# A change to a kernel

A Trainium2 kernel in raw Bass. Each change is traced through the code before it is run; then its result is given, and at the end why.

## The inputs

From the reference program:

~~~python
kernel_name = 'mk_gnn_preln_d4_gnn_r8_8a9d0d'
~~~

The reference program's inputs, by name, type and shape:

~~~text
x: float32 [6250, 128]
src: int32 [106250]
dst: int32 [106250]
edge_attr_128: float32 [106250, 128]
L0_gnn_g_token: float32 [1, 128]
L0_gnn_Wg_in_w: float32 [128, 128]
L0_gnn_Wg_in_b: float32 [128]
L0_gnn_ln1_g: float32 [128]
L0_gnn_ln1_b: float32 [128]
L0_gnn_eps: float32 []
L0_gnn_msg_w: float32 [128, 128]
L0_gnn_msg_b: float32 [128]
L0_gnn_lin_w: float32 [128, 128]
L0_gnn_lin_b: float32 [128]
L0_gnn_ln2_g: float32 [128]
L0_gnn_ln2_b: float32 [128]
L0_gnn_Wq: float32 [128, 64]
L0_gnn_Wk: float32 [128, 64]
L0_gnn_Wphi: float32 [64]
L0_gnn_Wy_w: float32 [128, 128]
L0_gnn_Wy_b: float32 [128]
L0_gnn_We_w: float32 [64, 128]
L0_gnn_We_b: float32 [128]
L0_gnn_ln3_g: float32 [128]
L0_gnn_ln3_b: float32 [128]
L0_gnn_ffn_w1: float32 [128, 256]
L0_gnn_ffn_b1: float32 [256]
L0_gnn_ffn_w2: float32 [256, 128]
L0_gnn_ffn_b2: float32 [128]
L1_gnn_u: float32 [64, 128]
L1_gnn_W0: float32 [128, 384]
L1_gnn_b0: float32 [128]
L1_gnn_W1: float32 [128, 128]
L1_gnn_b1: float32 [128]
L1_gnn_W2: float32 [128, 128]
L1_gnn_b2: float32 [128]
L1_gnn_g0: float32 [128]
L1_gnn_bt0: float32 [128]
L1_gnn_g1: float32 [128]
L1_gnn_bt1: float32 [128]
L1_gnn_g2: float32 [128]
L1_gnn_bt2: float32 [128]
L2_gnn_W_self: float32 [128, 128]
L2_gnn_W_inter: float32 [128, 128]
L3_gnn_W_msg: float32 [128, 128]
L3_gnn_b_msg: float32 [128]
L3_gnn_w_ih: float32 [384, 128]
L3_gnn_w_hh: float32 [384, 128]
L3_gnn_b_ih: float32 [384]
L3_gnn_b_hh: float32 [384]
L3_gnn_ln_gamma: float32 [128]
L3_gnn_ln_beta: float32 [128]
~~~

## The kernel

This version passes the check below. Parts that the changes do not touch are left out, as marked.

~~~python
import math
from contextlib import ExitStack
import concourse.bass as bass
from concourse import mybir
F32 = mybir.dt.float32
I32 = mybir.dt.int32
BF16 = mybir.dt.bfloat16
ALU = mybir.AluOpType
ACT = mybir.ActivationFunctionType
AX = mybir.AxisListType
P = 128
D = 128
N = 6250
E = 106250
NB = -(-N // P)
NP = NB * P
LAST = N - (NB - 1) * P
GB = 7
NG = NB // GB
GW = GB * P
EJ = E // P
ER = E - EJ * P
EC = EJ + 1
BT = 10
RING = 2 * BT
CHUNKS = -(-(E // P + NB) // RING) * RING
TURNS = CHUNKS // RING
BATCHES = CHUNKS // BT
# ... lines 29 to 31 left out
ATTN = 64
HID = 256
PAY = D + 3
ROW = D + PAY
KY = ATTN + D
# ... lines 37 to 41 left out
ADEEP = 3
LOW = -1.0e30
FAR = 1.0e6
CONST = {}
# ... lines 46 to 48 left out
    CONST[_n] = (_c, _w)
    _c += _w
CONST_W = _c
WEIGHTS = {}
# ... lines 53 to 60 left out
WEIGHTS_W = _c
ROWS = {}
# ... lines 63 to 67 left out
ROWS_W = _c
def gnn_kernel(nc, x, src, dst, src_c, dst_c, edge_attr, chunk_numbers, const, weights, rows, out):
    ctx = ExitStack()
    with ctx:
        def sb(name, shape, dt=F32):
            return ctx.enter_context(nc.sbuf_tensor(name, shape, dt))
        def sem(name):
            return ctx.enter_context(nc.semaphore(name))
# ... lines 76 to 78 left out
        xn_table = dram("xn_table", (NP, D))
        ky_table = dram("ky_table", (NP, KY))
        h2_table = dram("h2_table", (NP, D))
        h3_table = dram("h3_table", (NP, D))
        cst = sb("cst", [P, CONST_W])
        wts = sb("wts", [P, WEIGHTS_W])
        rws = sb("rws", [P, ROWS_W])
        big = sb("big", [P, 2 * NP])
        att = sb("att", [P, NB * SW])
        hst = sb("hst", [P, NB, D])
        qst = sb("qst", [P, NB, ATTN])
        ring = sb("ring", [P, RING, ROW])
        oh_f = sb("onehots", [P, 2 * (BT * P + 64)])
# ... lines 92 to 99 stand in the diff
        blk_s = sb("blk_s", [1, BATCHES * BSTRIDE], I32)
        blk_d = sb("blk_d", [1, (EJ // BT + 1) * BSTRIDE], I32)
        wide = sb("wide", [1, 1], I32)
# ... lines 103 to 109 stand in the diff
        pos = zpr[:, :, :, :].rearrange("p a b c -> p (a b c)")[:, 0:EC]
        sc = sb("sc", [P, BT])
        wexp = sb("wexp", [P, BT])
        mrun = sb("mrun", [P, 1])
        mb = sb("mb", [P, 3 * ADEEP])
# ... lines 115 to 118 left out
        bns = sb("bns", [P, 14 * 6])
        mv = sb("mv", [P, GB, 2])
        col = sb("col", [P, 32])
        cnt = sb("cnt", [P, NB])
# ... lines 123 to 125 left out
        tm1 = sb("tm1", [P, NB])
# ... lines 127 to 132 left out
        def c_(n, lo=0, hi=None):
            a, w = CONST[n]
            return cst[:, a + lo:a + (w if hi is None else hi)]
        def w_(n, lo=0, hi=None):
# ... lines 137 to 143 left out
        def along(v, w):
            return v.unsqueeze(2).to_broadcast([P, v.shape[1], w])
        HALVES = ((0, 4), (4, GB))
        def cols(v, q):
            return v[:, HALVES[q][0] * P:HALVES[q][1] * P]
        def c3(v, q):
            return cols(v, q).rearrange("p (b d) -> p b d", d=P)
        def at(t, q):
            lo, hi_ = HALVES[q]
# ... lines 153 to 158 stand in the diff
        xgrp = kyt[:, :, :].rearrange("p a b -> p (a b)")[:, 0:GW]
        q_f = qst[:, :, :].rearrange("p a b -> p (a b)")
        early = [q_f[:, i * GW:(i + 1) * GW] for i in range(3)]
        def g3(v):
            return v.rearrange("p (b d) -> p b d", b=GB)
        xn1 = big[:, 0:NP].rearrange("p (b d) -> p b d", d=D)
        agg = big[:, NP:2 * NP].rearrange("p (b d) -> p b d", d=D)
        acc_a = big[:, 0:NB * AGW].rearrange("p (b d) -> p b d", d=AGW)
        acc_p = big[:, 0:(NB + 1) * SW].rearrange("p (b d) -> p b d", d=SW)
        att3 = att[:, :].rearrange("p (b d) -> p b d", d=SW)
        xs = att[:, 0:NP].rearrange("p (b d) -> p b d", d=D)
        h_f = hst[:, :, :].rearrange("p b d -> p (b d)")
# ... lines 171 to 178 stand in the diff
        assert 7 * EC <= NP
        keyp = hi
        lob = big[:, o + 5 * EC:o + 5 * EC + 7 * P].rearrange("p (g e) -> p g e", e=P)
        behind = big[:, NB * AGW:NB * AGW + BT * (D + 2 * ATTN + 1)].rearrange("p (k d) -> p k d", k=BT)
        arows = [ring[:, 0:BT, :], ring[:, BT:RING, :], behind]
        ky_f = kyt[:, :, :].rearrange("p a b -> p (a b)")
# ... lines 185 to 189 left out
        chunks = onehotT[:, 0:CHUNKS]
        ge = oh_f[0:NB, 0:CHUNKS]
        one_e = oh_f[:, CHUNKS:CHUNKS + EC]
# ... lines 193 to 195 left out
        psC = ps[:, 3072:4096]
        psT = ps[:, 1024:1024 + BT * 64].bitcast(BF16)
        MCOL = 7 * 512
# ... lines 199 to 211 stand in the diff
                 "n2_o0 n2_r0 n2_ub n2_ubc "
                 "bn_ac bn_bias bn_w l1_mm l1_relu n3_o n3_T n3_hs n3_st "
                 "n4_in n4_m n4_T n4_Tc n4_mm n4_h n4_st n4_sum n4_mean n4_meanc "
                 "n5_s n5_sT n5_sTc n5_m n5_msg n5_T n5_Tc n5_rz n5_rza n5_nn n5_npre n5_n n5_hn n5_hnT n5_out n5_st "
                 "s_var s_std s_root s_rooted s_idx s_hold s_ps s_free").split()
        S = {n: sem(n) for n in names}
        s_pay = [sem(f"s_pay{i}") for i in range(2)]
        s_oh = [sem(f"s_oh{i}") for i in range(2)]
        s_row = [sem(f"s_row{i}") for i in range(ADEEP * BT)]
# ... lines 221 to 224 left out
        def opened(eng, names_, by=2):
            for n in names_:
                eng.sem_inc(S[n], by)
        class Chain:
# ... lines 229 to 235 left out
            def loop(self, turn, per):
                self.turn, self.per, self.first = turn, per, self.n
            def end(self, turns):
                assert self.n - self.first == self.per, (self.n - self.first, self.per)
                self.turn = None
                self.n = self.first + self.per * turns
        block = ctx.enter_context(nc.Block())
        def hold(eng):
            eng.sem_inc(S["s_hold"], 1)
        SCAT_TURNS = EJ // RING
# ... lines 246 to 250 left out
        def row_base(slot, n):
            if slot >= RING:
                uses = -(-(PADS - (slot - RING)) // BT) + (0 if n < 2 else len(range(2, BATCHES, ADEEP)))
            else:
                uses = columns_done(slot)
                uses += TURNS * (n > 0)
                uses += len(range(slot // BT, BATCHES, ADEEP)) * (n > 1)
                uses += columns_done(slot) * (n > 2)
            return 16 * uses
        PS0 = [0, CHUNKS, 2 * CHUNKS, 2 * CHUNKS + EC]
        def free(eng, n, bt, deep=2):
# ... lines 262 to 267 stand in the diff
            opened(sp, SP_OPEN, 16)
# ... lines 269 to 279 stand in the diff
                sp.dma_start(ring[:, h * BT:(h + 1) * BT, D:2 * D], ea[:, h * BT:(h + 1) * BT, :])\
                    .then_inc(s_pay[h], 16)
            with sp.Fori(1, SCAT_TURNS) as turn:
                for h in range(2):
                    for k in range(BT):
                        sp.wait_ge(s_row[h * BT + k], turn * 16)
                    sp.dma_start(ring[:, h * BT:(h + 1) * BT, D:2 * D],
                                 ea[:, bass.ds(turn * RING + h * BT, BT), :]).then_inc(s_pay[h], 16)
            for k in range(BT):
                sp.wait_ge(s_row[k], SCAT_TURNS * 16)
            sp.dma_start(ring[:, 0:BT, D:2 * D], ea[:, SCAT_TURNS * RING:EJ, :]).then_inc(s_pay[0], 16)
            sp.wait_ge(s_row[BT], SCAT_TURNS * 16)
            sp.dma_start(ring[0:ER, BT, D:2 * D], edge_attr[EJ * P:E, :]).then_inc(s_pay[1], 16)
            xt = xn_table.rearrange("(b p) d -> p b d", p=P)
            sp.wait_ge(S["xn1_ready"], NG)
            sp.dma_start(xt, xn1).then_inc(S["xn1_stored"], 16)
# ... lines 296 to 298 left out
            with sp.Fori(0, TURNS) as turn:
                for h in range(2):
                    free(sp, 0, turn * 2 + h)
                    sp.dma_start(ring[:, h * BT:(h + 1) * BT, D:ROW],
                                 pl[:, bass.ds(turn * RING + h * BT, BT), :]).then_inc(s_pay[h], 16)
            kt = ky_table.rearrange("(b p) d -> p b d", p=P)
            with sp.Fori(0, NG) as t:
                sp.wait_ge(S["n1_ky"], t * 2 + 4)
                sp.dma_start(kt[:, bass.ds(t * GB, GB), :], kyt[:, :, :]).then_inc(S["ky_stored"], 16)
            with sp.Fori(0, NG) as t:
                sp.wait_ge(S["zeroed"], 2)
# ... lines 310 to 319 left out
                sp.wait_ge(S["n5_out"], t * 2 + 4)
                sp.dma_start(out[:, bass.ds(t * GB, GB), :], g3(temps[7])).then_inc(S["n5_st"], 16)
# ... lines 322 to 329 stand in the diff
                    to = ring[:, k, 0:width] if k < RING else arows[2][:, k - RING, 0:width]
                    pool.indirect_dma_start(
# ... lines 332 to 346 stand in the diff
                    pool.wait_ge(S["s_ps"], PS0[n] + RING + EC)
                    with pool.Fori(0, EC) as c:
                        pool.wait_ge(S["f_done"], c + (1 + EC * (n - 2)))
                        hold(pool)
                        pool.tensor_copy(idx[:, 0:1], idx_d[:, bass.ds(c, 1)]).then_inc(S["f_idx"], 1)
                        pool.wait_ge(S["f_idx"], c + (1 + EC * (n - 2)))
                        hold(pool)
# ... lines 354 to 363 stand in the diff
                    pool.wait_ge(s_row[RING + i % BT], 16 * (i // BT))
                pool.indirect_dma_start(
                    out=payload, out_offset=bass.IndirectOffsetOnAxis(ap=padidx[:, i:i + 1], axis=0),
                    in_=padrow[:, :], in_offset=None, bounds_check=SLOTS - 1, oob_is_err=False)\
                    .then_inc(s_row[RING + i % BT], 16)
            pool.wait_ge(S["pos_ready"], 1)
            def scatter(turn, h, first=False):
                lot = slice(h * BT, (h + 1) * BT)
                pool.wait_ge(s_pay[h], turn * 16 + 16)
# ... lines 373 to 377 left out
                pool.tensor_copy(sidx[:, lot], pos[:, bass.ds(turn * RING + h * BT, BT)])\
                    .then_inc(S["s_idx"], 1)
                pool.wait_ge(S["s_idx"], turn * 2 + h + 1)
                hold(pool)
                for k in range(h * BT, (h + 1) * BT):
                    pool.indirect_dma_start(
                        out=payload, out_offset=bass.IndirectOffsetOnAxis(ap=sidx[:, k:k + 1], axis=0),
                        in_=ring[:, k, D:ROW], in_offset=None).then_inc(s_row[k], 16)
# ... lines 386 to 390 left out
            pool.wait_ge(s_pay[0], SCAT_TURNS * 16 + 16)
            pool.wait_ge(s_pay[1], SCAT_TURNS * 16 + 16)
            j = SCAT_TURNS * RING
            pool.tensor_copy(ring[:, 0:BT + 1, 2 * D + 1:ROW], ends[:, j:j + BT + 1, :])
            pool.tensor_copy(sidx[:, 0:BT + 1], pos[:, j:j + BT + 1]).then_inc(S["s_idx"], 2)
            pool.wait_ge(S["s_idx"], 2 * SCAT_TURNS + 2)
            for k in range(BT + 1):
                n = P if k < BT else ER
                pool.indirect_dma_start(
                    out=payload, out_offset=bass.IndirectOffsetOnAxis(ap=sidx[0:n, k:k + 1], axis=0),
                    in_=ring[0:n, k, D:ROW], in_offset=None).then_inc(s_row[k], 16)
# ... lines 402 to 423 stand in the diff
            pool.wait_ge(S["n4_st"], 16)
            pool.wait_ge(S["zeroed"], 4)
            by_dst(3, h3_table)
        @block.vector
        def _(dve):
            chain = Chain(dve, dve_step)
            v = nc.vector
            def bucket():
                dve.wait_ge(s_keys, 32)
                chain(v.tensor_scalar(hi_i, key_i, 7, None, ALU.arith_shift_right))
                chain(v.tensor_scalar(lo_i, key_i, P - 1, None, ALU.bitwise_and))
                v.tensor_copy(ends[:, :, 0], lo_i)
# ... lines 436 to 447 stand in the diff
                chain(v.tensor_scalar(chint[0:NB, 1:2], chint[0:NB, 0:1], 7, None, ALU.arith_shift_right))
                chain(v.tensor_scalar(chcol[0:NB, 0:1], chint[0:NB, 1:2], 1.0, None, ALU.max))
                v.tensor_scalar(chb[0:NB, :], c_("ones")[0:NB, :], chcol[0:NB, 0:1], float(P), ALU.mult, ALU.mult)\
                    .then_inc(S["k_counts"], 1)
                dve.wait_ge(S["k_sums"], 2)
                chain(v.tensor_scalar(tm1[:, :], psC[:, 64:64 + NB], 1.0, None, ALU.subtract))
# ... lines 454 to 458 left out
                chain(v.tensor_tensor(cnt[:, :], tt[:, :], endt[:, :], ALU.is_ge))
                chain(v.scalar_tensor_tensor(padidx[:, 0:NB], cnt[:, :], FAR, tt[:, :], ALU.mult, ALU.add))
                chain(v.tensor_scalar(chcol[:, 2:3], endt[:, NB - 1:NB], c_("part"), None, ALU.add))
                v.tensor_scalar(padidx[:, NB:NB + TAILS], chunks[:, 0:TAILS], float(P), chcol[:, 2:3],
                                ALU.mult, ALU.add).then_inc(S["pad_ready"], 1)
                dve.wait_ge(S["k_sums"], 3)
# ... lines 465 to 478 stand in the diff
                for k in range(n):
                    ins = v.bn_stats(bns[:, (lo + k) * 6:(lo + k) * 6 + 6], x3[:, k, :])
                chain(ins)
                hold(dve)
                for k in range(n):
                    ins = v.bn_aggr(mv[:, lo + k, :], bns[:, (lo + k) * 6:(lo + k) * 6 + 6])
# ... lines 485 to 501 left out
            def by_dst_chunks():
                G = -(-EC // P)
# ... lines 504 to 509 stand in the diff
                chain(v.memset(st[:, 0:16], 0.0))
                for at, op in ((0, ALU.min), (1, ALU.max)):
# ... lines 512 to 514 left out
                sti = rootv[:, 0:16].bitcast(I32)
# ... lines 516 to 520 left out
                v.tensor_tensor(lob, over(c_("ones"), G), along(st[:, 0:G], P), ALU.mult).then_inc(S["d_keys"], 1)
                dve.wait_ge(S["d_turned"], 2)
# ... lines 523 to 528 left out
                v.tensor_scalar(wide[:, :], st[0:1, 26:27], 2.0, None, ALU.is_ge).then_inc(S["d_wide"], 1)
            regs = [dve.alloc_register(f"dve_blk{k}") for k in range(BT)]
            def blocks(table, bt, count=BT):
                dve.load(regs[:count], table[0:1, bass.ds(bt * BSTRIDE, count)])
                return [dve.snap(r, min_val=0, max_val=NB - 1) for r in regs[:count]]
            def by_dst(n):
# ... lines 535 to 554 left out
                with dve.If_ne(w, 0):
                    v.memset(big[:, 0:(NB + 1) * SW], 0.0).then_inc(S["f_zero"], 1)
                    dve.wait_ge(S["f_zero"], n - 1)
                    with dve.Fori(0, EC) as c:
                        with dve.Fori(0, NB) as b:
                            i = c * NB + b
                            v.tensor_tensor(st[:, 1:2], key_d[:, bass.ds(c, 1)], low_d[:, bass.ds(c, 1)], ALU.add)\
                                .then_inc(S["f_step"], 1)
                            dve.wait_ge(S["f_step"], i * 2 + (1 + 2 * NB * EC * (n - 2)))
                            v.tensor_tensor(st[:, 0:1], st[:, 1:2], c_("starts")[:, bass.ds(b, 1)], ALU.subtract)\
                                .then_inc(S["f_step"], 1)
                            dve.wait_ge(S["f_step"], i * 2 + (2 + 2 * NB * EC * (n - 2)))
                            v.tensor_scalar(onehot[:, 0, :], c_("iota", 0, P), st[:, 0:1], None, ALU.is_equal)\
                                .then_inc(S["f_hot"], 1)
                            dve.wait_ge(S["f_ps"], i + (1 + NB * EC * (n - 2)))
                            a = acc_p[:, bass.ds(b, 1), :].rearrange("p a d -> p (a d)")
                            v.tensor_tensor(a, a, ps[:, 0:SW], ALU.add).then_inc(S["f_add"], 1)
                            dve.wait_ge(S["f_add"], i + (1 + NB * EC * (n - 2)))
                        v.memset(st[:, 2:3], 0.0).then_inc(S["f_done"], 1)
                v.memset(st[:, 3:4], 0.0).then_inc(S["added"], 1)
            opened(dve, DVE_OPEN)
# ... lines 576 to 589 stand in the diff
                norm(t, hg, g3(early[0]))
                chain(v.tensor_scalar(hg, g3(early[0]), 0.0, None, ALU.max))
            chain.end(NG)
            v.reduce_sum(early[2][:, 0:D], hst[:, :, :].rearrange("p b d -> p d b"), AX.X).then_inc(S["g_in"], 1)
            dve.wait_ge(S["g_out"], 1)
            chain(v.scalar_tensor_tensor(col[:, 0:1], psC[:, 0:1], 1.0 / N, w_("g_token"), ALU.mult, ALU.add))
            v.tensor_scalar(chb[:, :], c_("ones"), col[:, 0:1], None, ALU.mult).then_inc(S["g_in"], 1)
            dve.wait_ge(S["g_out"], 2)
            chain(v.tensor_tensor(early[2][:, 0:D], psC[:, 64:64 + D], r_("Wg_b"), ALU.add))
            chain(v.tensor_tensor(hst[:, :, :], hst[:, :, :], over(early[2][:, 0:D], NB), ALU.add))
            with dve.Fori(0, NG) as t:
# ... lines 601 to 604 left out
                v.tensor_tensor(xg, g3(early[1]), over(r_("ln1_b"), GB), ALU.add).then_inc(S["xn1_ready"], 1)
# ... lines 606 to 610 left out
            dve.sem_inc(S["s_free"], BANKS)
            with dve.Fori(0, TURNS) as turn:
                chain.loop(turn, 2 * BT + 2)
                for h in range(2):
                    bt = turn * 2 + h
                    lot = slice(h * BT, (h + 1) * BT)
                    dve.wait_ge(s_pay[h], turn * 16 + 16 + 16 * (SCAT_TURNS + 1))
                    chain(v.tensor_copy(meta_s[:, bass.ds(bt * BT, BT), :], ring[:, lot, 2 * D + 1:ROW]))
                    free(dve, 0, bt)
                    v.tensor_tensor(onehot[:, lot, :], over(c_("iota", 0, P), BT),
                                    along(meta_s[:, bass.ds(bt * BT, BT), 0], P), ALU.is_equal).then_inc(s_oh[h], 1)
# ... lines 622 to 632 left out
            dve.wait_ge(S["s_free"], BANKS + CHUNKS)
            chain(v.tensor_copy(deg[:, :], att3[:, :, D]))
            with dve.Fori(0, NG) as t:
# ... lines 636 to 649 left out
                for q in range(2):
                    lo, hi_ = HALVES[q]
# ... lines 652 to 663 left out
            v.memset(mb[:, :], LOW).then_inc(S["zeroed"], 1)
            dve.sem_inc(S["a_free"], 2 * APAIRS)
            def a_hot(bt, h):
                free(dve, 1, bt, ADEEP)
                v.tensor_tensor(abit[h], over(c_("iota", 0, P), BT), along(meta_s[:, bass.ds(bt * BT, BT), 0], P),
                                ALU.is_equal).then_inc(S["a_hot"], 1)
# ... lines 670 to 718 left out
            dve.wait_ge(S["a_free"], 2 * APAIRS + CHUNKS)
            chain(v.memset(st[:, 42:43], 0.0))
            v.memset(st[:, 43:44], 0.0).then_inc(S["zeroed"], 1)
# ... lines 722 to 724 left out
            v.tensor_scalar(cnt[:, :], mblk[:, 0:NB], mb[:, 0:1], None, ALU.subtract).then_inc(S["n2_sc"], 1)
# ... lines 726 to 728 left out
            with dve.Fori(0, NG) as t:
# ... lines 730 to 736 left out
                for q in range(2):
                    lo, hi_ = HALVES[q]
# ... lines 739 to 746 left out
                for q in range(2):
                    lo, hi_ = HALVES[q]
# ... lines 749 to 751 left out
                    chain(v.tensor_tensor(c3(T[2], q), c3(psA, q), over(r_("ffn_b2"), size(q)), ALU.add))
                    chain(v.tensor_tensor(c3(T[2], q), c3(T[2], q), hg, ALU.add))
                    dve.wait_ge(S["n2_xg"], t * 16 + 16)
                    chain(v.tensor_tensor(cols(T[2], q), cols(T[2], q), cols(xgrp, q), ALU.add))
                    norm(t * 4 + (4 * NG + 2 + q), c3(T[2], q), c3(T[4], q), lo, size(q))
                    v.tensor_scalar(cols(T[4], q), cols(T[4], q), 0.0, None, ALU.max).then_inc(S["n2_x"], 1)
# ... lines 758 to 769 stand in the diff
                root(2 + i, col[:, 17:18], col[:, 18:19])
                a, c = col[:, 4 + 2 * i:5 + 2 * i], col[:, 5 + 2 * i:6 + 2 * i]
                chain(v.tensor_tensor(a, col[:, 18:19], w_(f"g{i}"), ALU.mult))
# ... lines 773 to 787 stand in the diff
                gs = bass.ds(t * GB, GB)
                xg, hg = xs[:, gs, :], hst[:, gs, :]
                dve.wait_ge(S["n3_T"], t + 2)
                chain(v.tensor_tensor(xg, xg, g3(psA[:, 0:GW]), ALU.add))
# ... lines 792 to 794 left out
                v.tensor_tensor(g3(T[4]), hg, along(outn[:, gs], D), ALU.mult).then_inc(S["n3_hs"], 1)
# ... lines 796 to 798 left out
            v.memset(ring[:, :, D:D + 1], 1.0).then_inc(S["zeroed"], 1)
# ... lines 800 to 803 left out
            with dve.Fori(0, NG) as t:
                chain.loop(t, 2 * (3 + 4))
                T = temps
                for q in range(2):
                    dve.wait_ge(S["n4_in"], t * 2 + (q + 1))
                    v.tensor_tensor(cols(T[2], q), cols(T[0], q), cols(T[3], q), ALU.mult).then_inc(S["n4_m"], 1)
                for q in range(2):
                    lo, hi_ = HALVES[q]
# ... lines 812 to 825 left out
            v.tensor_scalar(col[:, 24:27], col[:, 20:23], 0.5, None, ALU.mult).then_inc(S["n4_meanc"], 1)
            chain(v.memset(big[:, 0:(NB + 1) * SW], 0.0))
            dve.wait_ge(S["n4_st"], 16)
            v.memset(ring[:, :, D:D + 1], 1.0).then_inc(S["zeroed"], 1)
# ... lines 830 to 860 left out
        def _(act):
            chain = Chain(act, act_step)
            a = nc.scalar
            def copy(out_, in_):
                return a.activation(out_, in_, ACT.Copy)
            def std(turn, lo=0, n=GB):
                act.wait_ge(S["s_var"], turn + 1)
                a.activation(nrm[:, 24 + lo:24 + lo + n], nrm[:, 16 + lo:16 + lo + n], ACT.Sqrt)\
                    .then_inc(S["s_std"], 1)
            def stds(turn):
                for q in range(2):
                    std(turn + q, HALVES[q][0], size(q))
# ... lines 873 to 881 stand in the diff
                for q in range(2):
                    act.wait_ge(S["n1_lin"], t * 2 + (q + 1))
                    copy(c3(T[0], q), agg[:, at(t, q), :]).then_inc(S["n1_agg"], 1)
                for q in range(2):
                    act.wait_ge(S["n1_T"], t * 6 + (q + 1))
                    copy(cols(T[1], q), cols(psA, q)).then_inc(S["n1_Tc"], 1)
                for q in range(2):
                    act.wait_ge(S["n1_T"], t * 6 + (q + 3))
                    copy(cols(T[0], q), cols(psA, q)).then_inc(S["n1_Tc"], 1)
# ... lines 891 to 895 left out
                for q in range(2):
                    lo, hi_ = HALVES[q]
                    act.wait_ge(S["n1_qky"], t * 2 + (q + 1))
                    pq = psB[:, lo * HID:hi_ * HID].rearrange("p (b d) -> p b d", d=HID)
                    copy(qst[:, at(t, q), :], pq[:, :, 0:ATTN]).then_inc(S["n1_q"], 1)
            act.wait_ge(S["zeroed"], 1)
            def a_turned(bt):
                act.wait_ge(S["a_T"], bt + 1)
                act.wait_ge(S["a_q"], bt)
                copy(onehotT[:, :], psT).then_inc(S["a_Tc"], 1)
            def a_tanh(bt, h):
                act.wait_ge(S["a_z"], bt + 1)
                a.activation(arows[h][:, :, KY:KY + ATTN], zt, ACT.Tanh).then_inc(S["a_e"], 1)
            def a_weights(bt, h):
# ... lines 910 to 912 left out
                before = (h - 1) % ADEEP
                a.activation(mb[:, 6 + h:7 + h], mb[:, before:before + 1], ACT.Exp, bias=mb[:, 3 + h:4 + h])
                chain(a.activation(wexp[:, :], sc[:, :], ACT.Exp, bias=mb[:, 3 + h:4 + h]))
            def a_weighted(bt, h):
                for k in range(BT):
                    if 2 * k >= BT:
# ... lines 919 to 924 stand in the diff
            a_weights(0, 0)
            a_weighted(0, 0)
            with act.Fori(0, BATCHES // ADEEP) as turn:
                chain.loop(turn, ADEEP * 3)
# ... lines 929 to 934 stand in the diff
            chain.end(BATCHES // ADEEP)
            act.wait_ge(S["zeroed"], 2)
            rooted(1)
            act.wait_ge(S["n2_sc"], 1)
            a.activation(endt[:, :], cnt[:, :], ACT.Exp).then_inc(S["n2_sce"], 1)
            act.wait_ge(S["n2_ubc"], 1)
            with act.Fori(0, NG) as t:
                T = temps
                act.wait_ge(S["n2_o0"], t * 2 + 2)
                for q in range(2):
                    lo, hi_ = HALVES[q]
                    ue = T[0][:, lo * ATTN:hi_ * ATTN].rearrange("p (b d) -> p b d", d=ATTN)
                    copy(ue, acc_a[:, at(t, q), D:D + ATTN]).then_inc(S["n2_ue"], 1)
                for q in range(2):
                    act.wait_ge(S["n2_T"], t * 6 + (q + 1))
                    copy(cols(T[1][0:ATTN, :], q), cols(psA[0:ATTN, :], q)).then_inc(S["n2_Tc"], 1)
# ... lines 951 to 962 left out
                for q in range(2):
                    act.wait_ge(S["n2_T"], t * 6 + (q + 5))
                    copy(cols(T[0], q), cols(psA, q))
                    copy(cols(T[1], q), cols(psC, q)).then_inc(S["n2_Tc"], 1)
                for q in range(2):
                    act.wait_ge(S["n2_o0"], t * 2 + (q + 3))
                    a.activation(h_f[:, bass.ds(t * GW + HALVES[q][0] * P, size(q) * P)], cols(psB, q), ACT.Relu,
                                 bias=col[:, 2:3]).then_inc(S["n2_r0"], 1)
            rooted(2)
            for i in (1, 2):
                with act.Fori(0, NG) as t:
                    act.wait_ge(S["l1_mm"], t + 1 + NG * (i - 1))
                    a.activation(big[:, bass.ds(t * GW + (i - 1) * NP, GW)], psB[:, 0:GW], ACT.Relu,
                                 bias=col[:, 10 + i:11 + i]).then_inc(S["l1_relu"], 1)
                rooted(2 + i)
            act.wait_ge(S["bn_ac"], 3)
            with act.Fori(0, NG) as t:
                act.wait_ge(S["n3_T"], t + 1)
# ... lines 981 to 986 stand in the diff
                T = temps
                for q in range(2):
                    act.wait_ge(S["n4_mm"], t * 2 + (q + 1))
                    copy(c3(T[0], q), acc_p[:, at(t, q), 0:D])
                    copy(c3(T[3], q), hst[:, at(t, q), :]).then_inc(S["n4_in"], 1)
                for i, (to, bank) in enumerate(((1, psA), (6, psC), (5, psA))):
                    for q in range(2):
# ... lines 994 to 1001 stand in the diff
                    act.wait_ge(S["n5_hnT"], t * 2 + (q + 1))
                    copy(c3(T[0], q), acc_p[:, at(t, q), 0:D])
                    copy(c3(T[3], q), hst[:, at(t, q), :]).then_inc(S["n5_s"], 1)
                for q in range(2):
                    act.wait_ge(S["n5_sT"], t * 2 + (q + 1))
                    copy(cols(T[1], q), cols(psA, q)).then_inc(S["n5_sTc"], 1)
                for q in range(2):
                    act.wait_ge(S["n5_T"], t * 2 + (q + 1))
                    a.activation(cols(T[0], q), cols(psA, q), ACT.Identity, bias=col[:, 3:4])
                    copy(cols(T[1], q), cols(psC, q)).then_inc(S["n5_Tc"], 1)
# ... lines 1012 to 1022 left out
        def _(pe):
# ... lines 1024 to 1035 left out
            def feats(dst_, pairs, q):
                lo, hi_ = HALVES[q][0] * P, HALVES[q][1] * P
# ... lines 1038 to 1042 left out
            def bucket():
# ... lines 1044 to 1048 left out
                before, upto = c_("before")[0:NB, :], c_("upto")[0:NB, :]
# ... lines 1050 to 1056 left out
                for lo in range(0, CHUNKS, 512):
                    hi_ = min(lo + 512, CHUNKS)
# ... lines 1059 to 1061 left out
            def by_dst_chunks():
                G = -(-EC // P)
                pe.wait_ge(S["d_keys"], 1)
# ... lines 1065 to 1069 left out
                ins.then_inc(S["d_turned"], 1)
                pe.wait_ge(S["d_keys"], 2)
# ... lines 1072 to 1075 left out
                ins.then_inc(S["d_turned"], 1)
            def by_dst(n):
                def body(bt, h, turn, count=BT):
                    pe.wait_ge(s_oh[h], turn + (1 + TURNS + (n - 2) * (SCAT_TURNS + 1)))
# ... lines 1080 to 1095 left out
                with pe.If_ne(w, 0):
                    with pe.Fori(0, EC) as c:
                        pe.wait_ge(S["f_row"], c * 16 + (16 + 16 * EC * (n - 2)))
                        hold(pe)
                        with pe.Fori(0, NB) as b:
                            pe.wait_ge(S["f_hot"], c * NB + b + (1 + NB * EC * (n - 2)))
                            m.matmul(ps[:, 0:SW], onehot[:, 0, :], ring[:, 0, 0:SW], start=True, stop=True)\
                                .then_inc(S["f_ps"], 1)
# ... lines 1104 to 1110 stand in the diff
            pe.wait_ge(S["g_in"], 2)
            m.matmul(psC[:, 64:64 + D], chb[:, :], w_("Wg"), start=True, stop=True).then_inc(S["g_out"], 1)
            by_dst_chunks()
            pe.wait_ge(S["d_wide"], 1)
            with pe.Fori(0, TURNS) as turn:
# ... lines 1116 to 1194 left out
            pe.wait_ge(S["a_free"], 2 * APAIRS + CHUNKS)
            m.matmul(psC[:, 0:1], w_("W0", 2 * D, 3 * D), w_("u"), start=True, stop=True).then_inc(S["n2_ub"], 1)
            with pe.Fori(0, NG) as t:
# ... lines 1198 to 1202 left out
                for q in range(2):
                    pe.wait_ge(S["n2_Tc"], t * 6 + (q + 1))
                    pe.wait_ge(S["n2_r0"], t * 2 + (q + 1))
# ... lines 1206 to 1225 left out
            for i in (1, 2):
# ... lines 1227 to 1230 left out
                with pe.Fori(0, NG) as t:
                    pe.wait_ge(S["l1_relu"], t + NG * (i - 1))
# ... lines 1233 to 1303 left out
    put("blocks", np.tile(np.arange(NB), (P, 1)))
# ... lines 1305 to 1307 left out
def kernel(**inputs):
# ... lines 1309 to 1329 left out
    def put(n, v):
        a, width = WEIGHTS[n]
# ... lines 1332 to 1359 left out
    for n, v in (("eps", L0["eps"]), ("Wg_b", L0["Wg_in_b"]), ("ln1_g", L0["ln1_g"]), ("ln1_b", L0["ln1_b"]),
# ... lines 1361 to 1363 left out
        a, width = ROWS[n]
# ... lines 1365 to 1377 left out
~~~

## The check

Each version is built for the chip and then run in the instruction-level simulator with its race detector on. The run must end, and the outputs must be finite and agree with the reference within bounds. A version can fail by a data race, a semaphore race, a deadlock, NaN or inf, wrong values, a read of memory that it has not written, or a refusal by the build. The simulator fills memory that was never written with NaN and refuses most reads of bytes that still belong to an earlier tile.

## Change 1, to the kernel above

~~~diff
--- before.py
+++ after.py
@@ -92,8 +92,8 @@
         onehot = oh_f[:, 0:RING * P].rearrange("p (k s) -> p k s", k=RING)
         identb = sb("identb", [P, P], BF16)
         onehotT = sb("onehotT", [P, BT * P])
-        meta_s = sb("meta_s", [P, CHUNKS + BT, 2])
-        idx_d = sb("idx_d", [P, EC], I32)
+        meta_s = sb("meta_s", [P, CHUNKS + 2 * BT, 2])
+        idx_d = sb("idx_d", [P, EC])
         key_d = sb("key_d", [P, EC])
         low_d = sb("low_d", [P, EC])
         ends = meta_s[:, 0:EC, :]
@@ -103,7 +103,6 @@
         idx = sb("idx", [P, ADEEP * BT], I32)
         sidx = sb("sidx", [P, RING], I32)
         padidx = sb("padidx", [P, NB + TAILS], I32)
-        padrow = sb("padrow", [P, PAY])
         kyt = sb("kyt", [P, GB, KY])
         zpr = sb("zpr", [P, 2, BT, ATTN])
         zt, pr = zpr[:, 0], zpr[:, 1]
@@ -153,6 +152,7 @@
             return bass.ds(t * GB + lo, hi_ - lo)
         def size(q):
             return HALVES[q][1] - HALVES[q][0]
+        padrow = kyt[:, 0, 0:PAY]
         ring_f = ring[:, :, :].rearrange("p a b -> p (a b)")
         temps = [ring_f[:, i * GW:(i + 1) * GW] for i in range(5)] + \
                 [oh_f[:, i * GW:(i + 1) * GW] for i in range(2)] + [onehotT[:, 0:GW]]
@@ -171,8 +171,9 @@
         o = NP
         hi_i = big[:, o:o + EC].bitcast(I32)
         lo_i = big[:, o + EC:o + 2 * EC].bitcast(I32)
+        masks = [big[:, o + i * EC:o + (i + 1) * EC].bitcast(I32) for i in (3, 0, 5)]
+        csums = [big[:, o + i * EC:o + (i + 1) * EC] for i in (4, 1, 6)]
         hi = big[:, o + 2 * EC:o + 3 * EC]
-        mask = big[:, o + 3 * EC:o + 4 * EC].bitcast(I32)
         csum = big[:, o + 4 * EC:o + 5 * EC]
         key_i = big[:, o + 5 * EC:o + 6 * EC].bitcast(I32)
         oth_i = big[:, o + 6 * EC:o + 7 * EC].bitcast(I32)
@@ -199,13 +200,14 @@
         def pair_at(h, k):
             return (4 + (h * BT + k) // 2 % APAIRS) * 512 + k % 2 * 256
         s_const = sem("s_const")
+        s_weights = sem("s_weights")
         s_keys = sem("s_keys")
         s_dkeys = sem("s_dkeys")
         s_x = sem("s_x")
         dve_step = sem("dve_step")
         act_step = sem("act_step")
         names = ("k_counts k_sums pad_ready pos_ready "
-                 "g_in g_out xn1_ready xn1_stored zeroed d_keys d_turned d_wide f_hot f_ps f_row f_idx f_done f_zero f_step f_add added "
+                 "g_in g_out xn1_ready xn1_stored zeroed d_keys d_turned d_wide d_idx k_step k_cnt f_hot f_ps f_row f_idx f_done f_zero f_step f_add added "
                  "n1_agg n1_T n1_Tc n1_msg n1_t n1_lin n1_z n1_qky n1_q n1_ky ky_stored "
                  "a_hot a_T a_Tc a_q a_z a_e a_bm a_mt a_mr a_mb a_w a_free "
                  "n2_sc n2_sce n2_ue n2_T n2_Tc n2_we n2_z n2_hid n2_relu n2_ffn n2_x n2_xg "
@@ -262,6 +264,10 @@
             eng.wait_ge(S["s_ps"], bt * BT + (PS0[n] + RING - (deep - 1) * BT))
         def product(n, bt, k):
             return bt * BT + (PS0[n] + RING + k + 1)
+        IDX0 = [2 * SCAT_TURNS + 2]
+        IDX0 += [IDX0[0] + BATCHES]
+        IDX0 += [IDX0[1] + BATCHES + 2]
+        IDX0 += [IDX0[2] + 2 * SCAT_TURNS + 2]
         FREE0 = {0: 0, 2: CHUNKS, 3: CHUNKS + EC}
         @block.sync
         def _(sp):
@@ -269,11 +275,11 @@
             sp.dma_start(key_i, src).then_inc(s_keys, 16)
             sp.dma_start(cst[:, :], const).then_inc(s_const, 16)
             sp.dma_start(oth_i, dst).then_inc(s_keys, 16)
+            sp.dma_start(chunks, chunk_numbers.to_broadcast([P, CHUNKS])).then_inc(s_const, 16)
             sp.dma_start(hst[:, :, :], x).then_inc(s_x, 16)
-            sp.dma_start(rws[:, :], rows.to_broadcast([P, ROWS_W])).then_inc(s_const, 16)
-            sp.dma_start(wts[:, :], weights).then_inc(s_const, 16)
-            sp.dma_start(chunks, chunk_numbers.to_broadcast([P, CHUNKS])).then_inc(s_const, 16)
-            sp.dma_start(idx_d[:, :], src_c).then_inc(s_dkeys, 16)
+            sp.dma_start(rws[:, :], rows.to_broadcast([P, ROWS_W])).then_inc(s_weights, 16)
+            sp.dma_start(wts[:, :], weights).then_inc(s_weights, 16)
+            sp.dma_start(idx_d[:, :].bitcast(I32), src_c).then_inc(s_dkeys, 16)
             sp.dma_start(low_d[:, :].bitcast(I32), dst_c).then_inc(s_dkeys, 16)
             ea = edge_attr[0:EJ * P, :].rearrange("(p j) f -> p j f", j=EJ)
             for h in range(2):
@@ -322,8 +328,7 @@
             sp.wait_ge(S["n5_st"], 16 * NG + 16)
         @block.gpsimd
         def _(pool):
-            def batch(n, bt, lot, table, width, index, count=BT):
-                pool.tensor_copy(idx[:, lot:lot + count], index(bt * BT, count)).then_inc(S["s_idx"], 1)
+            def batch(n, bt, lot, table, width, count=BT):
                 pool.wait_ge(S["s_idx"], bt + (IDX0[n] + 1))
                 hold(pool)
                 for k in range(lot, lot + count):
@@ -332,15 +337,14 @@
                         out=to, out_offset=None, in_=table,
                         in_offset=bass.IndirectOffsetOnAxis(ap=idx[:, k:k + 1], axis=0)).then_inc(s_row[k], 16)
             def by_dst(n, table):
-                index = lambda c, w: idx_d[:, bass.ds(c, w)]
                 with pool.Fori(0, SCAT_TURNS) as turn:
                     for h in range(2):
                         free(pool, n, turn * 2 + h)
                         hold(pool)
-                        batch(n, turn * 2 + h, h * BT, table, D, index)
+                        batch(n, turn * 2 + h, h * BT, table, D)
                 for h, count in ((0, BT), (1, 1)):
                     free(pool, n, SCAT_TURNS * 2 + h)
-                    batch(n, SCAT_TURNS * 2 + h, h * BT, table, D, index, count)
+                    batch(n, SCAT_TURNS * 2 + h, h * BT, table, D, count)
                 w = pool.alloc_register(f"pool_wide{n}")
                 pool.load([w], wide[0:1, 0:1])
                 with pool.If_ne(w, 0):
@@ -354,10 +358,6 @@
                         pool.indirect_dma_start(
                             out=ring[:, 0, 0:D], out_offset=None, in_=table,
                             in_offset=bass.IndirectOffsetOnAxis(ap=idx[:, 0:1], axis=0)).then_inc(S["f_row"], 16)
-            IDX0 = [2 * SCAT_TURNS + 2]
-            IDX0 += [IDX0[0] + BATCHES]
-            IDX0 += [IDX0[1] + BATCHES]
-            IDX0 += [IDX0[2] + 2 * SCAT_TURNS + 2]
             pool.wait_ge(S["pad_ready"], 1)
             for i in range(PADS):
                 if i >= BT:
@@ -402,22 +402,20 @@
             pool.wait_ge(S["xn1_stored"], 16)
             with pool.Fori(0, TURNS) as turn:
                 for h in range(2):
-                    pool.wait_ge(s_pay[h], turn * 16 + 16 + 16 * (SCAT_TURNS + 1))
                     free(pool, 0, turn * 2 + h)
                     hold(pool)
-                    batch(0, turn * 2 + h, h * BT, xn_table, D, lambda c, w: ring[:, h * BT:(h + 1) * BT, ROW - 1])
+                    batch(0, turn * 2 + h, h * BT, xn_table, D)
             pool.wait_ge(S["ky_stored"], 16 * NG + 16)
             pool.wait_ge(S["n1_q"], 2 * NG + 2)
             pool.wait_ge(S["zeroed"], 1)
-            other = lambda c, w: meta_s[:, bass.ds(c, w), 1]
             with pool.Fori(0, BATCHES // ADEEP) as turn:
                 for h in range(ADEEP):
                     free(pool, 1, turn * ADEEP + h, ADEEP)
                     hold(pool)
-                    batch(1, turn * ADEEP + h, h * BT, ky_table, KY, other)
+                    batch(1, turn * ADEEP + h, h * BT, ky_table, KY)
             assert BATCHES % ADEEP == 1
             free(pool, 1, BATCHES - 1, ADEEP)
-            batch(1, BATCHES - 1, 0, ky_table, KY, other)
+            batch(1, BATCHES - 1, 0, ky_table, KY)
             pool.wait_ge(S["n3_st"], 16 * NG + 16)
             pool.wait_ge(S["zeroed"], 3)
             by_dst(2, h2_table)
@@ -436,12 +434,15 @@
                 v.tensor_copy(ends[:, :, 1], oth_i)
                 chain(v.tensor_copy(hi, hi_i))
                 chain(v.memset(pos, 0.0))
-                with dve.Fori(0, NB) as b:
-                    chain.loop(b, 1)
-                    a = CONST["blocks"][0]
-                    chain(v.tensor_scalar(csum, hi, cst[:, bass.ds(b + a, 1)], 0.0, ALU.is_equal, ALU.add,
-                                          accum_out=cnt[:, bass.ds(b, 1)]))
-                chain.end(NB)
+                a = CONST["blocks"][0]
+                spare = (csums[0], csums[1], csums[2], csums[0], csums[1], csums[2], masks[0].bitcast(F32))
+                dve.sem_inc(S["k_cnt"], 2)
+                with dve.Fori(0, NB // 7) as b7:
+                    for j in range(7):
+                        dve.wait_ge(S["k_cnt"], b7 * 7 + (j + 1))
+                        v.tensor_scalar(spare[j], hi, cst[:, bass.ds(b7 * 7 + (a + j), 1)], 0.0, ALU.is_equal, ALU.add,
+                                        accum_out=cnt[:, bass.ds(b7 * 7 + j, 1)]).then_inc(S["k_cnt"], 1)
+                dve.wait_ge(S["k_cnt"], NB + 2)
                 v.memset(st[:, 0:1], 0.0).then_inc(S["k_counts"], 1)
                 dve.wait_ge(S["k_sums"], 1)
                 chain(v.tensor_scalar(chint[0:NB, 0:1], psC[0:NB, 0:1], float(P - 1), None, ALU.add))
@@ -465,14 +466,25 @@
                 chain(v.tensor_scalar(
                     blk_s[0:1, :].rearrange("p (b s) -> p b s", s=BSTRIDE)[:, :, 0:BT],
                     psA[0:1, 0:CHUNKS].rearrange("p (b k) -> p b k", k=BT), float(NB - 1), None, ALU.min))
-                with dve.Fori(0, NB) as b:
-                    chain.loop(b, 3)
-                    a = CONST["blocks"][0]
-                    chain(v.tensor_scalar(mask, hi, cst[:, bass.ds(b + a, 1)], None, ALU.is_equal))
-                    chain(v.tensor_tensor_scan(csum, one_e, mask, tm1[:, bass.ds(b, 1)], ALU.mult, ALU.add))
-                    hold(dve)
-                    chain(v.copy_predicated(pos, mask, csum))
-                chain.end(NB)
+                def block_mask(b, i):
+                    return v.tensor_scalar(masks[i], hi, cst[:, bass.ds(b + a, 1)], None, ALU.is_equal)
+                def block_count(b, i):
+                    return v.tensor_tensor_scan(csums[i], one_e, masks[i], tm1[:, bass.ds(b, 1)], ALU.mult, ALU.add)
+                chain(block_mask(0, 0))
+                block_count(0, 0).then_inc(S["k_step"], 1)
+                block_mask(1, 1).then_inc(S["k_step"], 1)
+                dve.sem_inc(S["k_step"], 1)
+                with dve.Fori(0, (NB - 1) // 3) as b3:
+                    for j in range(1, 4):
+                        b = b3 * 3 + j
+                        dve.wait_ge(S["k_step"], b3 * 9 + (3 * j - 1))
+                        block_count(b, j % 3).then_inc(S["k_step"], 1)
+                        dve.wait_ge(S["k_step"], b3 * 9 + 3 * j)
+                        block_mask(b + 1, (j + 1) % 3).then_inc(S["k_step"], 1)
+                        v.copy_predicated(pos, masks[(j - 1) % 3], csums[(j - 1) % 3]).then_inc(S["k_step"], 1)
+                assert (NB - 1) % 3 == 0
+                dve.wait_ge(S["k_step"], 3 * NB)
+                chain(v.copy_predicated(pos, masks[(NB - 1) % 3], csums[(NB - 1) % 3]))
                 v.memset(st[:, 0:1], 0.0).then_inc(S["pos_ready"], 1)
             def norm(turn, x3, z3, lo=0, n=GB, done=None):
                 hold(dve)
@@ -504,6 +516,9 @@
                 last = EC - (G - 1) * P
                 dve.wait_ge(s_dkeys, 32)
                 chain(v.tensor_copy(key_d[:, :], low_d[:, :].bitcast(I32)))
+                v.tensor_copy(csum, idx_d[:, :].bitcast(I32)).then_inc(S["d_idx"], 1)
+                dve.wait_ge(S["d_idx"], 1)
+                chain(v.tensor_copy(idx_d[:, :], csum))
                 chain(v.tensor_scalar(csum, key_d[:, :], 0.0, FAR, ALU.is_lt, ALU.mult))
                 v.tensor_tensor(keyp, key_d[:, :], csum, ALU.add).then_inc(S["d_keys"], 1)
                 dve.wait_ge(S["d_turned"], 1)
@@ -576,14 +591,15 @@
             opened(dve, ("n3_hs", "f_done"), 1)
             v.memset(padrow[:, :], 0.0)
             v.memset(rootv[:, :], 1.0)
-            v.memset(meta_s[:, CHUNKS:CHUNKS + BT, :], 0.0)
+            v.memset(meta_s[:, CHUNKS:CHUNKS + 2 * BT, :], 0.0)
             chain(v.memset(one_e, 1.0))
             chain(v.memset(padrow[:, D + 1:D + 2], LOW))
             chain(v.memset(ring[:, :, 2 * D:2 * D + 1], 1.0))
-            dve.wait_ge(s_const, 64)
+            dve.wait_ge(s_const, 32)
             v.tensor_copy(identb[:, :], c_("ident"))
             bucket()
             dve.wait_ge(s_x, 16)
+            dve.wait_ge(s_weights, 32)
             with dve.Fori(0, NG) as t:
                 chain.loop(t, 5)
                 hg = hst[:, bass.ds(t * GB, GB), :]
@@ -758,12 +774,14 @@
                 for q in range(2):
                     chain(v.tensor_copy(xs[:, at(t, q), :], c3(T[2], q)))
             chain.end(NG)
-            def batch_norm(i, arr):
+            def batch_norm(i, arr, signal, before, each):
                 n = 0
-                for lo in range(0, N, 512):
-                    hi_ = min(lo + 512, N)
-                    v.bn_stats(bns[:, n * 6:n * 6 + 6], arr[:, lo:hi_])
-                    n += 1
+                for g in range(NG):
+                    dve.wait_ge(S[signal], before + each * (g + 1))
+                    for q in range(2):
+                        lo = g * GW + HALVES[q][0] * P
+                        v.bn_stats(bns[:, n * 6:n * 6 + 6], arr[:, lo:min(lo + size(q) * P, N)])
+                        n += 1
                 chain(v.memset(st[:, 60:61], 0.0))
                 chain(v.bn_aggr(col[:, 16:18], bns[:, 0:n * 6]))
                 chain(v.tensor_scalar(col[:, 17:18], col[:, 17:18], EPS, None, ALU.add))
@@ -773,15 +791,13 @@
                 chain(v.tensor_tensor(col[:, 19:20], col[:, 16:17], a, ALU.mult))
                 chain(v.tensor_tensor(c, w_(f"bt{i}"), col[:, 19:20], ALU.subtract))
                 v.memset(st[:, 60:61], 0.0).then_inc(S["bn_ac"], 1)
-            dve.wait_ge(S["n2_r0"], 2 * NG + 2)
-            batch_norm(0, h_f)
+            batch_norm(0, h_f, "n2_r0", 2, 2)
             for i, arr in ((1, big[:, 0:NP]), (2, big[:, NP:2 * NP])):
                 dve.wait_ge(S["bn_bias"], i)
                 v.tensor_tensor(col[:, 10 + i:11 + i], psC[:, 0:1], w_(f"b{i}"), ALU.add)
                 v.tensor_scalar(chb[:, :], w_(f"W{i}"), col[:, 2 + 2 * i:3 + 2 * i], None, ALU.mult)\
                     .then_inc(S["bn_w"], 1)
-                dve.wait_ge(S["l1_relu"], NG * i)
-                batch_norm(i, arr)
+                batch_norm(i, arr, "l1_relu", NG * (i - 1), 1)
             with dve.Fori(0, NG) as t:
                 chain.loop(t, 6)
                 T = temps
@@ -873,9 +889,22 @@
             def rooted(at):
                 act.wait_ge(S["s_root"], at)
                 a.activation(rootv[:, 64:64 + NB], rootv[:, 0:NB], ACT.Sqrt).then_inc(S["s_rooted"], 1)
+            def indices(n):
+                def lay(bt, h, count=BT):
+                    free(act, n, bt)
+                    copy(idx[:, h * BT:h * BT + count], idx_d[:, bass.ds(bt * BT, count)]).then_inc(S["s_idx"], 1)
+                with act.Fori(0, SCAT_TURNS) as turn:
+                    for h in range(2):
+                        lay(turn * 2 + h, h)
+                lay(2 * SCAT_TURNS, 0)
+                lay(2 * SCAT_TURNS + 1, 1, 1)
             opened(act, ACT_OPEN)
             with act.Fori(0, 2 * NG) as t:
                 std(t)
+            with act.Fori(0, TURNS) as turn:
+                for h in range(2):
+                    act.wait_ge(s_pay[h], turn * 16 + 16 + 16 * (SCAT_TURNS + 1))
+                    copy(idx[:, h * BT:(h + 1) * BT], ring[:, h * BT:(h + 1) * BT, ROW - 1]).then_inc(S["s_idx"], 1)
             act.wait_ge(S["s_free"], BANKS + CHUNKS)
             with act.Fori(0, NG) as t:
                 T = temps
@@ -919,6 +948,10 @@
                         act.wait_ge(S["a_w"], bt * BT + (2 * k - 9))
                     a.activation(ahot[h][:, k, :], abit[h][:, k, :], ACT.Copy, scale=wexp[:, k:k + 1])\
                         .then_inc(S["a_w"], 1)
+            def a_index(bt, h):
+                copy(idx[:, h * BT:(h + 1) * BT], meta_s[:, bass.ds(bt * BT, BT), 1]).then_inc(S["s_idx"], 1)
+            for h in range(ADEEP):
+                a_index(h, h)
             a_turned(0)
             a_turned(1)
             a_tanh(0, 0)
@@ -929,6 +962,7 @@
                 for h in range(ADEEP):
                     bt, h1 = turn * ADEEP + h, (h + 1) % ADEEP
                     a_turned(bt + 2)
+                    a_index(bt + 3, h)
                     a_tanh(bt + 1, h1)
                     a_weights(bt + 1, h1)
                     a_weighted(bt + 1, h1)
@@ -981,6 +1015,7 @@
                 a.activation(temps[0], big[:, bass.ds(t * GW + NP, GW)], ACT.Identity, bias=col[:, 9:10],
                              scale=col[:, 8:9]).then_inc(S["n3_o"], 1)
                 std(t + 8 * NG)
+            indices(2)
             act.wait_ge(S["added"], 1)
             rooted(5)
             with act.Fori(0, NG) as t:
@@ -994,8 +1029,9 @@
                         act.wait_ge(S["n4_T"], t * 6 + (2 * i + q + 1))
                         copy(cols(T[to], q), cols(bank, q)).then_inc(S["n4_Tc"], 1)
                 stds(t * 2 + 9 * NG)
+            act.wait_ge(S["n4_meanc"], 1)
+            indices(3)
             act.wait_ge(S["added"], 2)
-            act.wait_ge(S["n4_meanc"], 1)
             with act.Fori(0, NG) as t:
                 T = temps
                 for q in range(2):
@@ -1104,7 +1140,7 @@
             opened(pe, PE_OPEN)
             opened(pe, ("n3_T",), 1)
             pe.sem_inc(S["s_ps"], RING)
-            pe.wait_ge(s_const, 64)
+            pe.wait_ge(s_const, 32)
             bucket()
             pe.wait_ge(S["g_in"], 1)
             m.matmul(psC[:, 0:1], early[2][:, 0:D], c_("ones", 0, 1), start=True, stop=True).then_inc(S["g_out"], 1)
~~~

### Trace

1. Hunks in order.
- `meta_s` grows to CHUNKS+20 columns; `idx_d` becomes F32; the `padrow` tensor is dropped.
- `padrow` becomes `kyt[:, 0, 0:PAY]`.
- `masks` and `csums` use slots 3,0,5 and 4,1,6 of `big` at offset NP.
- New semaphores: `s_weights`, `d_idx`, `k_step`, `k_cnt`.
- `IDX0` moves out, with +2 at entry 2.
- Input DMAs are reordered and split over `s_const` and `s_weights`.
- Pool `batch` no longer writes `idx`; ACT does, through `indices`, a TURNS loop and `a_index`.
- `bucket` gets a 7-way counting loop and a 3-deep mask/scan/predicate pipeline.
- `by_dst_chunks` converts `idx_d`.
- `batch_norm` reads per group. ACT waits on `n4_meanc` before `indices(3)`. PE waits `s_const` 32.

2. Constants: NB=49, NP=6272, EJ=830, ER=10, EC=831, CHUNKS=880, TURNS=44, BATCHES=88, SCAT_TURNS=41, NG=7, GW=896.

3. Does any index run past `meta_s`? The last loop trip has bt=86 and calls `a_index(89, 2)`, which reads columns 890..899. The size is 900, and 880..899 are zeroed by the changed memset. It closes.

4. Does `padrow` in `kyt` survive until the pad DMAs have read it? PAY=131 fits in KY=192. The readers are the pad scatters. `kyt` is next written in the n1 phase, after the chunk loop, which needs payload loads. The SP wait between scatters and payload loads falls in lines 296 to 298, left out. `row_base` counts the pad uses of slots RING and up, so those completions are tracked. Other aliases of `ky_f` (lines 185 to 189) are left out. No printed early write hits it.

5. Input semaphores: `s_const` receives cst and chunks, 32 in total. `s_weights` receives rws and wts, 32. Each wait takes the full sum, so no partial DMA count can meet it. Of these, bucket uses only constants and `chunks`. The first `norm` and `w_("g_token")` follow `dve.wait_ge(s_weights, 32)`. PE's `w_("Wg")` follows `g_in` 2, incremented by DVE later still.

6. Counting loop. `dve.sem_inc(S["k_cnt"], 2)` precedes every counted instruction. Instruction i waits for i+1, so i-1 predecessors are complete. Scratch reuse: i=3 rewrites csums[0] from i=0 and waits 4, so 0 and 1 are done. i=7 reuses i=3's scratch and waits 8, so 0..5 are done. The last wait is 51 = 49+2. csums[1] is `lo_i` and csums[2] is `oth_i`; both were copied to `ends` before two chained instructions. The slots end at 7*831=5817, inside 6272, and `hi` in slot 2 is not touched.

7. Mask pipeline. In trip b the increments are count(b)=3b+1, mask(b+1)=3b+2, pred(b-1)=3b+3.
- count(b) waits 3b-1, which is mask(b). Its csums slot was read by pred(b-3), number 3b-3.
- mask(b+1) waits 3b, which is pred(b-2), the last reader of that mask slot.
- pred(b-1) needs count(b-1), number 3b-2, and pred(b-2) for `pos`.
- Trip b=25 waits 74 and 75. Trip b=48 waits 143 and 144.
- The total is 3+48*3=147=3*NB, and the last predicate uses slot 0, matching mask(48).

8. Is the prologue as ordered as the steady state? It issues count(0) with an increment, mask(1) with an increment, then `dve.sem_inc(S["k_step"], 1)`. Trip 1 waits for 2 and then reads masks[1]. The PSUM page of the Trainium skill says a sequencer-only increment waits for dispatch of earlier engine instructions, not completion. If this one lands early, 2 is met by it plus count(0), with mask(1) still in flight. The next wait, 3, does need all three. So one wait is exposed if `sem_inc` is sequencer-only and is modelled so. Neither the printed code nor the Trainium skill says how this builder method is carried out or tracked. This stays a real risk.

9. mask(49) reads one column past `blocks`. Its result is never consumed. The CONST order (lines 46 to 48) is left out. `starts` is another constant whose place is unseen, so the bound is not decided. The final predicate follows a wait with no `hold`. Its operands are static, and `bn_aggr` in `batch_norm` likewise follows a wait without `hold`.

10. `idx` in phase 0. ACT writes half h after `s_pay[h]`, whose load SP issued after `free(sp, 0, bt)`. That needs s_ps 10*bt+10, so batches up to bt-2 are multiplied and their gathers, which read `idx`, are complete. SP overwrites the `ROW - 1` column two batches later, after products that depend on the gather, hence on the `s_idx` increment. The increment numbers are 85..172; pool waits bt+85.

11. Phase 1. There are 3 prologue increments plus 87, 90 in all, which is BATCHES+2 and matches `IDX0[1] + BATCHES + 2`. `a_index(bt+3, h)` overwrites batch bt's slot. The previous trip's `a_tanh(bt, ...)` waited `a_z` at bt+1. z for bt is formed from gathered rows, though the forming lines are left out. Batch 87 uses slot 0, laid at bt=84. Slots for 88 and 89 are never gathered.

12. Phases 2 and 3. `lay` makes 82+2=84 increments, matching 2*SCAT_TURNS+2. The last lay copies column 830 into idx column 10. `free(act, 2, 0)` needs 1770, already reached; at bt=2 it needs 1790, i.e. batch 0 multiplied. ACT finishes its n3 work before `indices(2)`, so pool's wait on `n3_st` gets its data. `n4_meanc` is incremented before DVE's by_dst(3), so no cycle appears.

13. Conversion of `idx_d`: DVE converts the int32 values to fp32 in csum, waits `d_idx` 1, and copies them back as fp32. Node numbers are below 2^24, so exact. ACT and the wide-path pool copy both convert to int32. PSUM is not involved.

14. `batch_norm`: n2_r0 waits are 4,6,...,16 and the old bound was 16. l1_relu waits are 1..7, then 8..14. There are 14 pieces, filling `bns`' 84 columns. The last covers 5888..6249, 362 columns. Pieces were already unequal before (106 last), so aggregation handles counts. `bns` is rewritten only after chained aggregates.

15. Weighing: the counts for `s_idx`, `k_cnt`, `k_step` and the norms close. The riskiest access is trip 1's read of masks[1], covered by `dve.wait_ge(S["k_step"], b3 * 9 + (3 * j - 1))` only if the third prologue increment follows the two before it. If that order is not honoured, the first failure would be a race in bucket. The one-column overread ranks next. With everything else closing, a pass is forecast with moderate confidence.

Verdict before the run: it passes the check (chance of passing: 62 in 100).

### Result

The version failed with a data race.

~~~text
RaceCondition: Single-core race (core 0)
READ(big) without proper synchronization with prior op WRITE(big) which is DVE instruction #80, but this READ is only synchronized with DVE instructions through #79.
Prior Instruction I-1645 : DVE TensorScalarPtr out=[dt.int32@big_set+6272:[[12544, 128], [1, 831]]] in=[dt.float32@big_set+7934:[[12544, 128], [1, 831]], dt.float32@cst_set+739:[[837, 128], [1, 1]]] op0=AluOpType.is_equal reverse0=False op1=AluOpType.bypass reverse1=False apply_transpose=False is_tensor_scalar_addr=False is_scalar_tensor_tensor=False is_tensor_tensor_scan=False negate_second_output=False  update:S[k_step]++1
Current Instruction I-1657 : DVE TensorScalarPtr out=[dt.float32@big_set+7103:[[12544, 128], [1, 831]]] in=[dt.float32@onehots_set+880:[[2688, 128], [1, 831]], dt.float32@tm1_set:R[DVE_tmp_1664][[49, 128], [1, 1]], dt.int32@big_set+6272:[[12544, 128], [1, 831]]] op0=AluOpType.mult reverse0=False op1=AluOpType.add reverse1=False apply_transpose=False is_tensor_scalar_addr=False is_scalar_tensor_tensor=True is_tensor_tensor_scan=True negate_second_output=False  update:S[k_step]++1
~~~

## Trying a fix

Step 8 found it. I-1645 is `block_mask(1, 1)`, DVE #80, writing `masks[1]` at `big`+6272; I-1657 is trip 1's `block_count`. Its wait for 2 counts #79 and the bare `sem_inc`. That increment must follow both counted instructions' completion.

~~~diff
--- before.py
+++ after.py
@@ -474,4 +474,5 @@
                 block_count(0, 0).then_inc(S["k_step"], 1)
                 block_mask(1, 1).then_inc(S["k_step"], 1)
+                dve.wait_ge(S["k_step"], 2)
                 dve.sem_inc(S["k_step"], 1)
                 with dve.Fori(0, (NB - 1) // 3) as b3:
~~~

The new wait can be met only by `block_count(0, 0)` and `block_mask(1, 1)`, so the mask is complete before the third increment. The total stays 147 and no wait can block for good. Column 49 past `blocks` is 739 - 1 + 49 = 787, inside the 837 of `cst`. The later phases have not been shown to pass; left-out aliases of `kyt` and `idx` orders are the remaining risk. Chance of passing: 77 in 100.

The patched version passed the check.

The run confirms that a mask held complete before the bare increment ends the race, and no later fault showed in the check; the patched version was not run on a chip. The patch cures the fault: trip 1's first wait was meant to cover these two, and as written it could be met without `block_mask(1, 1)`. The two may still overlap each other. A wait for 3 right after `dve.sem_inc(S["k_step"], 1)` would also serve, so the "must" before the patch is too strict: the bare increment may land early if the wait counts it as well as both producers.

## Why change 1 failed

The deciding rule is on the Trainium skill's PSUM page, which counts semaphore operations among the sequencer-only instructions: such an increment waits for earlier instructions to be dispatched, not completed. Before the change, each mask, scan and predicate was chained.

A chip is likely exposed, not run: the skill's VectorE page reports stale tail reads between adjacent dependent operations without a semaphore, though measured on other operations, and no Vector engine operation stands between these two.

The trace in hindsight. Step 8 reached the pair and the arithmetic, then left them as a "real risk" on the false ground that how `dve.sem_inc` is carried out was unstated. The same step had already cited the rule for sequencer-only increments. The printed call is attached to no engine instruction, and neither `block_count(0, 0)` nor `block_mask(1, 1)` was chained or waited for before it, so the risk could have been called a fault.

Step 7 was loose: "count(b) waits 3b-1, which is mask(b)" holds at b=1 only if the bare increment arrives last. Its later trips stand, since their increments sit on the instructions themselves and the wait for 3 needs all three prologue increments.

Step 15 let the many closed counts outweigh the one open wait. The preset of `k_cnt` in step 6 is a different case: it deliberately lets a count start while the one before it is unfinished, and no needed producer hides behind it.

The overread of step 9, a single column past `blocks` at column 787 of `cst`, stands unchanged in the patched version and was not what failed.

To carry over. When completion increments and a bare `sem_inc` share one semaphore, as in this pipeline's prologue, check whether a wait's value can be reached by the bare increment in place of the producer it must cover. Either finish the producers before the bare increment or count it as arriving first.
